# A change to a kernel

A Trainium2 kernel in Tile for eight cores. Each change is traced through the code before it is run; then its result is given, and at the end why.

## The inputs

From the reference program:

~~~python
kernel_name = 'mk_macaron_d1_jaxref_r8_aba1bb'
~~~

The reference program's inputs, by name, type and shape, before any split over the cores:

~~~text
L0_attn_x: bfloat16 [16, 256, 128]
L0_attn_w_q: bfloat16 [16, 128, 64]
L0_attn_w_k: bfloat16 [16, 128, 64]
L0_attn_w_v: bfloat16 [16, 128, 64]
L0_attn_w_o: bfloat16 [1024, 128]
L0_ffn_gate_weight: bfloat16 [8, 128]
L0_ffn_ln_gamma: bfloat16 [128]
L0_ffn_ln_beta: bfloat16 [128]
L0_ffn_wi: bfloat16 [8, 128, 512]
L0_ffn_wo: bfloat16 [8, 512, 128]
L0_ffn_conf_w1: bfloat16 [64, 128]
L0_ffn_conf_b1: bfloat16 [64]
L0_ffn_conf_w2: bfloat16 [1, 64]
L0_ffn_conf_b2: bfloat16 [1]
L0_ffn_comp_w: bfloat16 [1, 128]
L0_ffn_comp_b: bfloat16 [1]
~~~

## The kernel

This version passes the check below.

~~~python
import concourse.bass as bass
import concourse.tile as tile
from concourse import mybir
from concourse.masks import make_identity
F32 = mybir.dt.float32
BF = mybir.dt.bfloat16
F16 = mybir.dt.float16
ALU = mybir.AluOpType
ACTF = mybir.ActivationFunctionType
AX = mybir.AxisListType
EPS = 1e-5
NE = 8
CAP = 256
NSLOT = 1024
LIM = 128
RLO, RHI = 1e-30, 1e30
I32 = mybir.dt.int32
ALL = [list(range(8))]
def input_shard_spec():
    return {"L0_attn_x": (("core_a", "core_b", "hbm"), None, None)}
def kernel(tc, ins, outs):
    nc = tc.nc
    ins = {k: v[tuple(slice(None) for _ in v.shape)] for k, v in ins.items()}
    outs = [o[tuple(slice(None) for _ in o.shape)] for o in outs]
    V, S, T, G = nc.vector, nc.scalar, nc.tensor, nc.gpsimd
    with (
        tc.sbuf_pool(name="cst", bufs=1) as cst,
        tc.sbuf_pool(name="wk", bufs=1) as wk,
        tc.sbuf_pool(name="rot", bufs=2) as rot,
        tc.psum_pool(name="pa", bufs=2) as pa,
        tc.psum_pool(name="pb", bufs=4) as pb,
        tc.manual_schedule(engines={mybir.EngineType.PE, mybir.EngineType.Activation, mybir.EngineType.DVE}),
    ):
        def psA(dtype=F32, w=1024):
            return pa.tile([128, w], dtype, name="psA", tag="psA")
        def psB(dtype=F32, w=512):
            return pb.tile([128, w], dtype, name="psB", tag="psB")
        X = wk.tile([128, 4, 128], BF, name="X")
        gw = cst.tile([10, 128], BF, name="gw")
        nc.sync.dma_start(out=X[:].rearrange("p (b r) h -> p b r h", b=2),
                          in_=ins["L0_attn_x"].rearrange("b (p r) h -> p b r h", r=2))
        nc.scalar.dma_start(out=gw[0:8, :], in_=ins["L0_ffn_gate_weight"])
        nc.scalar.dma_start(out=gw[8:9, :], in_=ins["L0_ffn_ln_gamma"].rearrange("(o h) -> o h", o=1))
        nc.sync.dma_start(out=gw[9:10, :], in_=ins["L0_ffn_ln_beta"].rearrange("(o h) -> o h", o=1))
        WI = cst.tile([128, NE, 512], BF, name="WI")
        WO = cst.tile([128, NE, 4, 128], BF, name="WO")
        nc.sync.dma_start(out=WI[:], in_=ins["L0_ffn_wi"].rearrange("e h i -> h e i"))
        nc.sync.dma_start(out=WO[:], in_=ins["L0_ffn_wo"].rearrange("e (p c) h -> p e c h", c=4))
        WQ = cst.tile([128, 16, 64], BF, name="WQ")
        WK = cst.tile([128, 16, 64], BF, name="WK")
        WV = cst.tile([128, 16, 64], BF, name="WV")
        WP = cst.tile([128, 8, 128], BF, name="WP")
        nc.sync.dma_start(out=WQ[:], in_=ins["L0_attn_w_q"].rearrange("h d k -> d h k"))
        nc.sync.dma_start(out=WK[:], in_=ins["L0_attn_w_k"].rearrange("h d k -> d h k"))
        nc.sync.dma_start(out=WV[:], in_=ins["L0_attn_w_v"].rearrange("h d k -> d h k"))
        nc.sync.dma_start(out=WP[:], in_=ins["L0_attn_w_o"].rearrange("(c p) d -> p c d", p=128))
        WIv = WI[:].rearrange("h e (i c) -> h e i c", c=4)
        S.preload_act_table_set("natural_log_exp_and_others")
        ones = cst.tile([128, 512], BF, name="ones")
        V.memset(ones[:], 1.0)
        eps1 = cst.tile([128, 1], F32, name="eps1")
        V.memset(eps1[:], EPS)
        eps2 = cst.tile([128, 1], F32, name="eps2")
        V.memset(eps2[:], EPS * EPS)
        pid = V.partition_id()
        idb = cst.tile([128, 128], BF, name="idb")
        make_identity(nc, idb[:])
        tie = cst.tile([128, NE], F32, name="tie")
        G.iota(tie[:], pattern=[[1, NE]], base=0, channel_multiplier=0, allow_small_or_imprecise_dtypes=True)
        us = cst.tile([128, 128], BF, name="us")
        G.affine_select(out=us[:], in_=ones[:, 0:128], pattern=[[1, 128]], compare_op=ALU.is_gt, fill=0.0,
                        base=0, channel_multiplier=-1)
        ui = cst.tile([128, 128], BF, name="ui")
        G.affine_select(out=ui[:], in_=ones[:, 0:128], pattern=[[1, 128]], compare_op=ALU.is_ge, fill=0.0,
                        base=0, channel_multiplier=-1)
        class Moe:
            pass
        def warm(n, w=512):
            p = psB()
            for _ in range(n):
                T.matmul(p[:, 0:w], ones[:, 0:128], ones[:, 0:w], start=True, stop=True)
        def m_new(x, nm):
            M = Moe()
            M.x, M.nm = x, nm
            for f in ("st", "mv", "r", "nb", "xn", "xnT", "mx", "oh", "d", "rk", "slot", "base", "gk", "pl", "pr", "wt"):
                setattr(M, f, {})
            return M
        def tl(M, f, b, shape, dt=F32):
            if b in getattr(M, f):
                return getattr(M, f)[b]
            t = wk.tile(shape, dt, name=f"{M.nm}{f}{b}")
            getattr(M, f)[b] = t
            return t
        def m_stat(M, b, i):
            if i == 0:
                tl(M, "st", b, [128, 2, 6])
                tl(M, "mv", b, [128, 2, 2])
            V.bn_stats(out=M.st[b][:, i, :], in_=M.x[b][:, i, :])
            if i == 1:
                for k in range(2):
                    V.bn_aggr(out=M.mv[b][:, k, :], in_=M.st[b][:, k, :])
        def m_rs(M, b, two=True):
            w = 4 if two else 2
            a = wk.tile([128, w], F32, name=f"{M.nm}a{b}")
            if two:
                S.activation(a[:, 2:4], M.mv[b][:, :, 1], ACTF.Ln, scale=1.0 + EPS, bias=eps2[:])
            S.activation(a[:, 0:2], M.mv[b][:, :, 1], ACTF.Ln, bias=eps1[:])
            r = tl(M, "r", b, [128, w])
            S.activation(r[:], a[:], ACTF.Exp, scale=-0.5)
        def m_xn(M, b, engines):
            r, mv = M.r[b], M.mv[b]
            w = 2 if r.shape[1] == 4 else 0
            xn = tl(M, "xn", b, [128, 2, 128], BF)
            if "S" in engines:
                nb = tl(M, "nb", b, [128, 2])
                V.scalar_tensor_tensor(out=nb[:], in0=mv[:, :, 0], scalar=-1.0, in1=r[:, w:w + 2], op0=ALU.mult,
                                       op1=ALU.mult)
            for i in range(2):
                if engines[i] == "S":
                    S.activation(xn[:, i, :], M.x[b][:, i, :], ACTF.Identity, scale=r[:, w + i:w + i + 1],
                                 bias=nb[:, i:i + 1])
                else:
                    (V if engines[i] == "V" else G).tensor_scalar(
                        out=xn[:, i, :], in0=M.x[b][:, i, :], scalar1=mv[:, i, 0:1], scalar2=r[:, w + i:w + i + 1],
                        op0=ALU.subtract, op1=ALU.mult)
        def m_tr(M, b):
            pt = psB(BF, 1024)
            for i in range(2):
                T.transpose(pt[:, i * 128:(i + 1) * 128], M.xn[b][:, i, :], idb[:])
            xnT = tl(M, "xnT", b, [128, 256], BF)
            V.tensor_copy(xnT[:], pt[:, 0:256])
        def mm(o, l, rr, st=False, last=False):
            T.matmul(o, l, rr, start=st, stop=last, skip_group_check=True)
        def m_logit(M, b):
            pl = M.pl[b] = psB()
            for i, g in enumerate((bh, bl)):
                mm(pl[:, 0:16], ones[:, 0:128], g[:].rearrange("p j e -> p (j e)"), st=i == 0)
            for i in range(2):
                for g in (gh, gl):
                    mm(pl[:, 8 * i:8 * i + 8], M.xnT[b][:, i * 128:(i + 1) * 128], g[:], last=g is gl)
        def b8(t2):
            return t2.unsqueeze(2).to_broadcast([128, 2, 8])
        def be(t8):
            return t8.unsqueeze(1).to_broadcast([128, 2, 8])
        def m_top(M, b):
            L = M.pl[b][:, 0:16].rearrange("p (j e) -> p j e", j=2)
            mx = tl(M, "mx", b, [128, 2])
            V.tensor_reduce(out=mx[:], in_=L, axis=AX.X, op=ALU.max)
            oh = tl(M, "oh", b, [128, 2, 8], BF)
            V.tensor_tensor(out=oh[:], in0=L, in1=b8(mx[:]), op=ALU.is_ge)
            d = tl(M, "d", b, [128, 2, 8])
            V.tensor_tensor(out=d[:], in0=L, in1=b8(mx[:]), op=ALU.subtract)
        def m_rank(M, b):
            pr = M.pr[b] = psB()
            oh = M.oh[b]
            f = oh[:].rearrange("p j e -> p (j e)")
            mm(pr[:, 0:16], us[:], f, st=True)
            mm(pr[:, 0:8], us[:], oh[:, 1, :])
            mm(pr[:, 8:16], ui[:], oh[:, 0, :], last=b == 0)
            if b == 1:
                for q in range(2):
                    mm(pr[:, 0:16].rearrange("p (j e) -> p j e", j=2), ones[:, 0:128], be(M.oh[0][:, q, :]))
                for q in range(4):
                    mm(pr[:, 16:24], ones[:, 0:128], M.oh[q // 2][:, q % 2, :], last=q == 3)
        def m_slot(M, b):
            prv = M.pr[b][:, 0:16].rearrange("p (j e) -> p j e", j=2)
            ok = wk.tile([128, 2, 8], F32, name=f"{M.nm}ok{b}")
            V.scalar_tensor_tensor(out=ok[:], in0=prv, scalar=float(LIM), in1=M.oh[b][:], op0=ALU.is_lt, op1=ALU.mult)
            sl = wk.tile([128, 2, 8], F32, name=f"{M.nm}sl{b}")
            V.tensor_tensor(out=sl[:], in0=prv, in1=be(ebase[:]), op=ALU.add)
            V.tensor_tensor(out=sl[:], in0=sl[:], in1=ok[:], op=ALU.mult)
            slot = tl(M, "slot", b, [128, 2])
            V.tensor_reduce(out=slot[:], in_=sl[:], axis=AX.X, op=ALU.add)
            rk = tl(M, "rk", b, [128, 2, 8])
            V.tensor_copy(rk[:], prv)
        def m_base(M, b):
            hr = wk.tile([128, 2, 2], F32, name=f"{M.nm}hr{b}")
            G.tensor_scalar(out=hr[:, 0, :], in0=M.r[b][:, 0:2], scalar1=0.5, scalar2=1.0, op0=ALU.mult, op1=ALU.add)
            G.tensor_tensor(out=hr[:, 1, :], in0=M.mv[b][:, :, 0], in1=M.r[b][:, 0:2], op=ALU.mult)
            G.tensor_scalar(out=hr[:, 1, :], in0=hr[:, 1, :], scalar1=-0.5, scalar2=None, op0=ALU.mult)
            base = tl(M, "base", b, [128, 2, 128])
            for i in range(2):
                G.tensor_scalar(out=base[:, i, :], in0=M.x[b][:, i, :], scalar1=hr[:, 0, i:i + 1],
                                scalar2=hr[:, 1, i:i + 1], op0=ALU.mult, op1=ALU.add)
        def m_dsel(M, hf, j):
            V.tensor_scalar(out=M.D[:, hf, j, :], in0=iota[:, hf * 512:(hf + 1) * 512],
                            scalar1=M.slot[j // 2][:, j % 2:j % 2 + 1], scalar2=None, op0=ALU.is_equal)
        def second(M):
            r2 = wk.tile([128, 4, 8], F32, name="o_r2", tag="o_r2")
            for b in range(2):
                rb = r2[:, 2 * b:2 * b + 2, :]
                V.tensor_scalar(out=rb, in0=M.rk[b][:], scalar1=float(LIM - 1), scalar2=0.0, op0=ALU.subtract,
                                op1=ALU.max)
                V.tensor_tensor(out=rb, in0=rb, in1=M.oh[b][:], op=ALU.mult)
            with tc.For_i(0, NE, 1) as e:
                s2 = wk.tile([128, 4], F32, name="o_s2", tag="o_s2")
                V.tensor_copy(s2[:], r2[:, :, bass.ds(e, 1)].rearrange("p j o -> p (j o)"))
                D2 = wk.tile([128, 4, 128], BF, name="o_D2", tag="o_D2")
                p2 = psB()
                c2 = psB(BF, 1024)
                for j in range(4):
                    V.tensor_scalar(out=D2[:, j, :], in0=iota[:, 0:128], scalar1=s2[:, j:j + 1], scalar2=None,
                                    op0=ALU.is_equal)
                    T.matmul(p2[:, 0:128], M.xn[j // 2][:, j % 2, :], D2[:, j, :], start=j == 0, stop=j == 3)
                for j in range(4):
                    T.transpose(c2[:, j * 128:(j + 1) * 128], D2[:, j, :], idb[:])
                C2 = wk.tile([128, 512], BF, name="o_C2", tag="o_C2")
                V.tensor_copy(C2[:], c2[:, 0:512])
                X2 = wk.tile([128, 128], BF, name="o_X2", tag="o_X2")
                V.tensor_scalar(out=X2[:], in0=p2[:, 0:128], scalar1=gam, scalar2=bet, op0=ALU.mult, op1=ALU.add)
                wi2 = wk.tile([128, 512], BF, name="o_wi", tag="o_wi")
                V.tensor_copy(wi2[:], WI[:, bass.ds(e, 1), :].rearrange("h o i -> h (o i)"))
                wo2 = wk.tile([128, 4, 128], BF, name="o_wo", tag="o_wo")
                V.tensor_copy(wo2[:], WO[:, bass.ds(e, 1), :, :].rearrange("p o c h -> p (o c) h"))
                wi2v = wi2[:].rearrange("h (i c) -> h i c", c=4)
                h2 = psA()
                for c in range(4):
                    T.matmul(h2[:, c * 128:(c + 1) * 128], wi2v[:, :, c], X2[:], start=True, stop=True)
                H2 = wk.tile([128, 4, 128], BF, name="o_H2", tag="o_H2")
                S.activation(H2[:].rearrange("p c t -> p (c t)"), h2[:, 0:512], ACTF.Gelu)
                o2 = h2[:, 512:640]
                for c in range(4):
                    T.matmul(o2, H2[:, c, :], wo2[:, c, :], start=c == 0, stop=c == 3)
                e2 = wk.tile([128, 128], BF, name="o_e2", tag="o_e2")
                V.tensor_copy(e2[:], o2)
                q2 = psA()
                for j in range(4):
                    T.matmul(q2[:, j * 128:(j + 1) * 128], C2[:, j * 128:(j + 1) * 128], e2[:], start=True, stop=True)
                for j in range(4):
                    V.scalar_tensor_tensor(out=M.base[j // 2][:, j % 2, :], in0=q2[:, j * 128:(j + 1) * 128],
                                           scalar=M.gk[j // 2][:, j % 2:j % 2 + 1], in1=M.base[j // 2][:, j % 2, :], op0=ALU.mult, op1=ALU.add)
        def m_alloc(M):
            M.D = wk.tile([128, 2, 4, 512], BF, name="D", tag="D")
            M.XT = wk.tile([128, NSLOT], BF, name="XT", tag="XT")
            M.C = wk.tile([128, NE, 512], BF, name="C", tag="C")
        def m_main(M, emit, done, pre=None, last=False):
            nm = M.nm
            D, XT, C = M.D, M.XT, M.C
            cnt = wk.tile([128, 8], F32, name=nm + "cnt")
            S.copy(cnt[:], M.pr[1][:, 16:24])
            every = wk.tile([128, 8, 8], F32, name=nm + "every")
            with tc.collective(replica_groups=ALL, shared_outs=[every[:]], sems=1) as cc:
                (rs,) = cc.sems
                cc.remote_dma_broadcast_einops(every[:], cnt[:], remote_sem=rs, repeat="R p e -> S p R e")
                cc.wait_inc(rs, 16, acquire=[every[:]])
            for b in range(2):
                S.activation(M.d[b][:], M.d[b][:], ACTF.Exp)
            S.preload_act_table(ACTF.Gelu)
            s16 = wk.tile([128, 4], F16, name=nm + "s16")
            for b in range(2):
                S.copy(s16[:, 2 * b:2 * b + 2], M.slot[b][:])
            pds = [psB(), psB()]
            def disp(hf, j):
                T.matmul(pds[hf][:], M.xn[j // 2][:, j % 2, :], D[:, hf, j, :], start=j == 0, stop=j == 3)
            phs, eos, pos = {}, {}, {}
            def ffn1(k):
                ph = phs[k] = psA()
                for a in range(2):
                    e = 2 * k + a
                    for c in range(4):
                        o = a * 512 + c * 128
                        T.matmul(ph[:, o:o + 128], WIv[:, e, :, c], XT[:, e * 128:(e + 1) * 128],
                                 start=True, stop=True)
            Hs = {}
            def gelu(k):
                H = Hs[k] = rot.tile([128, 2, 4, 128], BF, name="H")
                S.activation(H[:].rearrange("p a c t -> p (a c t)"), phs[k][:], ACTF.Gelu)
            def ffn2(k):
                po = pos[k] = psB()
                for a in range(2):
                    for c in range(4):
                        T.matmul(po[:, a * 128:(a + 1) * 128], Hs[k][:, a, c, :], WO[:, 2 * k + a, c, :],
                                 start=c == 0, stop=c == 3)
            def evac(k):
                eo = eos[k] = rot.tile([128, 256], BF, name="eo")
                V.tensor_copy(eo[:], pos[k][:, 0:256])
            def onehots(k):
                for e in (2 * k, 2 * k + 1):
                    V.tensor_scalar(out=C[:, e, :], in0=bc[:], scalar1=pidx[:, e:e + 1], scalar2=None, op0=ALU.is_equal)
            for j in range(4):
                if (0, j) not in done:
                    m_dsel(M, 0, j)
            for j in range(4):
                disp(0, j)
            S.activation(XT[:, 0:512], pds[0][:], ACTF.Identity, scale=gam, bias=bet)
            for j in range(4):
                if (1, j) not in done:
                    m_dsel(M, 1, j)
            for j in range(4):
                disp(1, j)
            ffn1(0)
            gelu(0)
            V.tensor_scalar(out=XT[:, 512:1024], in0=pds[1][:], scalar1=gam, scalar2=bet, op0=ALU.mult, op1=ALU.add)
            ffn1(1)
            gelu(1)
            pbc = psB(F16, 1024)
            for j in range(4):
                T.transpose(pbc[:, j * 128:(j + 1) * 128], s16[:, j:j + 1].to_broadcast([128, 128]), id16[:])
            bc = wk.tile([128, 512], F16, name=nm + "bc")
            V.tensor_copy(bc[:], pbc[:, 0:512])
            if pre:
                pre()
            onehots(0)
            m_base(M, 0)
            m_base(M, 1)
            ffn1(2)
            gelu(2)
            ffn2(0)
            evac(0)
            onehots(1)
            pcs = [psB(), psB()]
            def comb(k):
                for j in range(4):
                    for a in range(2):
                        i = j % 2
                        T.matmul(pcs[j // 2][:, i * 128:(i + 1) * 128], C[:, 2 * k + a, j * 128:(j + 1) * 128],
                                 eos[k][:, a * 128:(a + 1) * 128], start=(k == 0 and a == 0 and i == 0),
                                 stop=(k == 3 and a == 1), skip_group_check=True)
            sm = wk.tile([128, 4], F32, name=nm + "sm")
            off = wk.tile([128, 8], F32, name=nm + "off")
            em = wk.tile([128, 8, 8], F32, name=nm + "em")
            wt = wk.tile([128, 4], F32, name=nm + "wt")
            cm = wk.tile([128, 1], F32, name=nm + "cm")
            flag = wk.tile([128, 1], I32, name=nm + "flag")
            grs = [wk.tile([128, 2, 8], F32, name=f"{nm}gr{b}") for b in range(2)]
            for b in range(2):
                V.tensor_reduce(out=sm[:, 2 * b:2 * b + 2], in_=M.d[b][:], axis=AX.X, op=ALU.add)
            V.tensor_reduce(out=cm[:], in_=cnt[:], axis=AX.X, op=ALU.max)
            ffn1(3)
            gelu(3)
            ffn2(1)
            comb(0)
            V.tensor_tensor(out=em[:], in0=every[:].rearrange("p r e -> p e r"),
                            in1=mask[:].unsqueeze(1).to_broadcast([128, 8, 8]), op=ALU.mult)
            V.reciprocal(wt[:], sm[:])
            evac(1)
            V.tensor_reduce(out=off[:], in_=em[:], axis=AX.X, op=ALU.add)
            V.tensor_scalar(out=flag[:], in0=cm[:], scalar1=float(LIM), scalar2=None, op0=ALU.is_gt)
            onehots(2)
            for b in range(2):
                V.tensor_tensor(out=grs[b][:], in0=M.rk[b][:], in1=be(off[:]), op=ALU.add)
            onehots(3)
            for b in range(2):
                V.scalar_tensor_tensor(out=grs[b][:], in0=grs[b][:], scalar=float(CAP), in1=M.oh[b][:],
                                       op0=ALU.is_lt, op1=ALU.mult)
            ffn2(2)
            comb(1)
            evac(2)
            for b in range(2):
                gk = tl(M, "gk", b, [128, 2])
                V.tensor_reduce(out=gk[:], in_=grs[b][:], axis=AX.X, op=ALU.add)
            for b in range(2):
                V.scalar_tensor_tensor(out=M.gk[b][:], in0=M.gk[b][:], scalar=0.5, in1=wt[:, 2 * b:2 * b + 2],
                                       op0=ALU.mult, op1=ALU.mult)
            comb(2)
            ffn2(3)
            evac(3)
            comb(3)
            more = nc.values_load(flag[0:1, 0:1], min_val=0, max_val=1)
            with tc.If(more > 0):
                second(M)
            if not last:
                S.preload_act_table_set("natural_log_exp_and_others")
            for b in range(2):
                for i in range(2):
                    emit(2 * b + i, pcs[b][:, i * 128:(i + 1) * 128], M.gk[b][:, i:i + 1], M.base[b][:, i, :])
        M1 = m_new([X[:, 0:2, :], X[:, 2:4, :]], "m1")
        for j in range(4):
            m_stat(M1, j // 2, j % 2)
        pgw = psB(BF, 1024)
        T.transpose(pgw[:, 0:10], gw[:], idb[0:10, 0:10])
        gate10 = cst.tile([128, 10], F32, name="gate10")
        S.copy(gate10[:], pgw[:, 0:10])
        gate, gam, bet = gate10[:, 0:8], gate10[:, 8:9], gate10[:, 9:10]
        gg = cst.tile([128, 8], F32, name="gg")
        G.tensor_scalar(out=gg[:], in0=gate, scalar1=gam, scalar2=None, op0=ALU.mult)
        gh = cst.tile([128, 8], BF, name="gh")
        gl = cst.tile([128, 8], BF, name="gl")
        G.tensor_copy(gh[:], gg[:])
        G.tensor_tensor(out=gl[:], in0=gg[:], in1=gh[:], op=ALU.subtract)
        bg = cst.tile([128, 8], F32, name="bg")
        G.tensor_scalar(out=bg[:], in0=gate, scalar1=bet, scalar2=None, op0=ALU.mult)
        G.tensor_scalar(out=tie[:], in0=tie[:], scalar1=-(2.0 ** -24), scalar2=None, op0=ALU.mult)
        G.tensor_tensor(out=bg[:], in0=bg[:], in1=tie[:], op=ALU.add)
        bh = cst.tile([128, 2, 8], BF, name="bh")
        bl = cst.tile([128, 2, 8], BF, name="bl")
        bgb = bg[:].unsqueeze(1).to_broadcast([128, 2, 8])
        G.tensor_copy(bh[:], bgb)
        G.tensor_tensor(out=bl[:], in0=bgb, in1=bh[:], op=ALU.subtract)
        m_rs(M1, 0)
        m_rs(M1, 1)
        ebase = cst.tile([128, NE], F32, name="ebase")
        G.iota(ebase[:], pattern=[[128, NE]], base=1, channel_multiplier=0, allow_small_or_imprecise_dtypes=True)
        iota = cst.tile([128, NSLOT], F16, name="iota")
        G.iota(iota[:], pattern=[[1, NSLOT]], base=1, channel_multiplier=0, allow_small_or_imprecise_dtypes=True)
        id16 = cst.tile([128, 128], F16, name="id16")
        G.tensor_copy(id16[:], idb[:])
        pidx = cst.tile([128, NE], F32, name="pidx")
        G.iota(pidx[:], pattern=[[128, NE]], base=1, channel_multiplier=1, allow_small_or_imprecise_dtypes=True)
        mtab = cst.tile([128, 8, 8], F32, name="mtab")
        G.memset(mtab[:], 1.0)
        G.affine_select(out=mtab[:], in_=mtab[:], pattern=[[1, 8], [-1, 8]], compare_op=ALU.is_gt, fill=0.0,
                        base=0, channel_multiplier=0)
        vaug = wk.tile([128, 4, 16, 65], BF, name="vaug")
        G.memset(vaug[:, :, :, 64:65], 1.0)
        m_xn(M1, 0, "VS")
        m_xn(M1, 1, "VS")
        warm(6)
        m_tr(M1, 0)
        m_tr(M1, 1)
        warm(1)
        m_logit(M1, 0)
        m_logit(M1, 1)
        m_top(M1, 0)
        m_top(M1, 1)
        warm(1)
        m_rank(M1, 0)
        m_rank(M1, 1)
        warm(3)
        m_slot(M1, 0)
        m_slot(M1, 1)
        m_alloc(M1)
        mask = cst.tile([128, 8], F32, name="mask")
        x1 = [wk.tile([128, 2, 128], F32, name=f"x1{b}") for b in range(2)]
        A = m_new(x1, "at")
        def emit1(j, pcj, wkj, basej):
            b, i = divmod(j, 2)
            V.scalar_tensor_tensor(out=x1[b][:, i, :], in0=pcj, scalar=wkj, in1=basej, op0=ALU.mult, op1=ALU.add)
            if i == 1:
                m_stat(A, b, 0)
                m_stat(A, b, 1)
                m_rs(A, b, two=False)
                if b == 0:
                    m_xn(A, 0, "VS")
        m_main(M1, emit1, (), pre=lambda: V.tensor_copy(
            mask[:], mtab[:, bass.ds(pid, 1), :].rearrange("p a r -> p (a r)")))
        base2 = {}
        x2 = [wk.tile([128, 2, 128], F32, name=f"x2{b}") for b in range(2)]
        QK = wk.tile([128, 16, 512], BF, name="QK")
        wqf = WQ[:].rearrange("d h k -> d (h k)")
        wkf = WK[:].rearrange("d h k -> d (h k)")
        wvf = WV[:].rearrange("d h k -> d (h k)")
        def a_base(b):
            hr = wk.tile([128, 2, 2], F32, name=f"athr{b}")
            G.tensor_scalar(out=hr[:, 0, :], in0=A.r[b][:, 0:2], scalar1=1.0, scalar2=None, op0=ALU.add)
            G.tensor_tensor(out=hr[:, 1, :], in0=A.mv[b][:, :, 0], in1=A.r[b][:, 0:2], op=ALU.mult)
            G.tensor_scalar(out=hr[:, 1, :], in0=hr[:, 1, :], scalar1=-1.0, scalar2=None, op0=ALU.mult)
            bs = base2[b] = wk.tile([128, 2, 128], F32, name=f"base2{b}")
            for i in range(2):
                G.tensor_scalar(out=bs[:, i, :], in0=x1[b][:, i, :], scalar1=hr[:, 0, i:i + 1],
                                scalar2=hr[:, 1, i:i + 1], op0=ALU.mult, op1=ALU.add)
        def vproj(j, hf):
            p = psB()
            T.matmul(p[:], A.xnT[j // 2][:, (j % 2) * 128:(j % 2 + 1) * 128], wvf[:, hf * 512:(hf + 1) * 512],
                     start=True, stop=True)
            S.copy(vaug[:, j, hf * 8:(hf + 1) * 8, 0:64], p[:].rearrange("p (h k) -> p h k", h=8))
        def qkproj(u):
            b, hp = divmod(u, 8)
            p = psB()
            for i, w in enumerate((wqf, wkf)):
                T.matmul(p[:, i * 256:(i + 1) * 256], w[:, hp * 128:(hp + 1) * 128], A.xnT[b][:], start=True, stop=True)
            V.tensor_copy(QK[:, u, :], p[:])
        PTs, zns, zts, paccs = {}, {}, {}, {}
        rcs = wk.tile([128, 16, 4], F32, name="rcs")
        def score(u):
            ps = psA()
            for mi in range(2):
                for a in range(2):
                    T.matmul(ps[:, a * 512 + mi * 256:a * 512 + mi * 256 + 256],
                             QK[64 * a:64 * a + 64, u, 256 + mi * 128:256 + mi * 128 + 128],
                             QK[64 * a:64 * a + 64, u, 0:256], start=True, stop=True)
            PT = PTs[u] = rot.tile([128, 2, 2, 256], BF, name="PT", bufs=3)
            S.activation(PT[:].rearrange("p a m q -> p (a m q)"), ps[:], ACTF.Exp, scale=0.125)
        def pv(u, mid=None):
            b, hp = divmod(u, 8)
            PT = PTs[u]
            pz = psB()
            for qt in range(2):
                for a in range(2):
                    o = (qt * 2 + a) * 65
                    for mi in range(2):
                        T.matmul(pz[:, o:o + 65], PT[:, a, mi, qt * 128:(qt + 1) * 128],
                                 vaug[:, 2 * b + mi, 2 * hp + a, :], start=mi == 0, stop=mi == 1)
            pzv = pz[:, 0:260].rearrange("p (g k) -> p g k", g=4)
            rc = rcs[:, u, :]
            V.reciprocal(rc, pzv[:, :, 64])
            if mid:
                mid()
            if hp % 2 == 0:
                zns[u // 2] = rot.tile([128, 2, 256], BF, name="zn", bufs=3)
            V.tensor_tensor(out=zns[u // 2][:, :, (hp % 2) * 128:(hp % 2 + 1) * 128].rearrange(
                                "p q (a k) -> p q a k", a=2),
                            in0=pzv[:, :, 0:64].rearrange("p (q a) k -> p q a k", q=2),
                            in1=rc.rearrange("p (q a) -> p q a", q=2).unsqueeze(3).to_broadcast([128, 2, 2, 64]),
                            op=ALU.mult)
        def ztr(g):
            pzt = psB(BF, 1024)
            for qt in range(2):
                for c in range(2):
                    T.transpose(pzt[:, (qt * 2 + c) * 128:(qt * 2 + c + 1) * 128],
                                zns[g][:, qt, c * 128:(c + 1) * 128], idb[:])
            zT = zts[g] = rot.tile([128, 512], BF, name="zT", bufs=2)
            V.tensor_copy(zT[:], pzt[:, 0:512])
        def zproj(g):
            b, k = divmod(g, 4)
            if k == 0:
                paccs[b] = psB()
            po = paccs[b]
            for qt in range(2):
                for c in range(2):
                    mm(po[:, qt * 128:(qt + 1) * 128], zts[g][:, (qt * 2 + c) * 128:(qt * 2 + c + 1) * 128],
                       WP[:, 2 * k + c, :], st=k == 0 and c == 0 and qt == 0, last=k == 3 and c == 1)
        M3 = m_new(x2, "m3")
        def zout(b):
            for i in range(2):
                V.tensor_tensor(out=x2[b][:, i, :], in0=paccs[b][:, i * 128:(i + 1) * 128], in1=base2[b][:, i, :],
                                op=ALU.add)
        def attn_max():
            QKF = QK[:].rearrange("p u t -> p (u t)")
            VF = vaug[:].rearrange("p j h k -> p j (h k)")
            Z2 = wk.tile([128, 4, 1024], BF, name="g_Z")
            with tc.For_i(0, 8, 1) as hp:
                qk = wk.tile([128, 2, 512], BF, name="g_q", tag="g_q")
                vd = wk.tile([128, 4, 130], BF, name="g_v", tag="g_v")
                for b in range(2):
                    V.tensor_copy(qk[:, b, :], QKF[:, bass.ds(hp * 512 + b * 4096, 512)])
                V.tensor_copy(vd[:], VF[:, :, bass.ds(hp * 130, 130)])
                for b in range(2):
                    for a in range(2):
                        for qt in range(2):
                            p = slice(64 * a, 64 * a + 64)
                            ps = psB()
                            T.matmul(ps[:, 0:256], qk[p, b, qt * 128:qt * 128 + 128],
                                     qk[p, b, 256:512], start=True, stop=True)
                            nm = wk.tile([128, 1], F32, name="g_nm", tag="g_nm")
                            V.tensor_reduce(out=nm[:], in_=ps[:, 0:256], axis=AX.X, op=ALU.max)
                            V.tensor_scalar(out=nm[:], in0=nm[:], scalar1=-0.125, scalar2=None, op0=ALU.mult)
                            P = wk.tile([128, 256], BF, name="g_P", tag="g_P")
                            S.activation(P[:], ps[:, 0:256], ACTF.Exp, scale=0.125, bias=nm[:])
                            pt = psB(BF, 1024)
                            for mi in range(2):
                                T.transpose(pt[:, mi * 128:(mi + 1) * 128], P[:, mi * 128:(mi + 1) * 128], idb[:])
                            PT = wk.tile([128, 256], BF, name="g_PT", tag="g_PT")
                            V.tensor_copy(PT[:], pt[:, 0:256])
                            pz = psB()
                            for mi in range(2):
                                T.matmul(pz[:, 0:65], PT[:, mi * 128:(mi + 1) * 128],
                                         vd[:, 2 * b + mi, a * 65:a * 65 + 65],
                                         start=mi == 0, stop=mi == 1)
                            rc = wk.tile([128, 1], F32, name="g_rc", tag="g_rc")
                            V.reciprocal(rc[:], pz[:, 64:65])
                            V.tensor_scalar(out=Z2[:, 2 * b + qt, bass.ds(hp * 128 + a * 64, 64)],
                                            in0=pz[:, 0:64], scalar1=rc[:], scalar2=None, op0=ALU.mult)
            for j in range(4):
                zt = wk.tile([128, 1024], BF, name="g_zt", tag="g_zt")
                pt = psB(BF, 1024)
                for c in range(8):
                    T.transpose(pt[:, c * 128:(c + 1) * 128], Z2[:, j, c * 128:(c + 1) * 128], idb[:])
                V.tensor_copy(zt[:], pt[:])
                po = psB()
                for c in range(8):
                    T.matmul(po[:, 0:128], zt[:, c * 128:(c + 1) * 128], WP[:, c, :], start=c == 0, stop=c == 7)
                V.tensor_tensor(out=x2[j // 2][:, j % 2, :], in0=po[:, 0:128], in1=base2[j // 2][:, j % 2, :], op=ALU.add)
        m_xn(A, 1, "GG")
        warm(2)
        m_tr(A, 0)
        qkproj(0)
        qkproj(1)
        vproj(0, 0)
        score(0)
        vproj(1, 0)
        qkproj(2)
        a_base(0)
        a_base(1)
        todo = {
            0: [lambda: vproj(0, 1)],
            1: [lambda: vproj(1, 1)],
            3: [lambda: m_tr(A, 1)],
            4: [lambda: vproj(2, 0)],
            5: [lambda: vproj(3, 0)],
            7: [lambda: vproj(2, 1)],
            8: [lambda: vproj(3, 1)],
            10: [lambda: zout(0), lambda: m_stat(M3, 0, 0), lambda: m_stat(M3, 0, 1)],
            11: [lambda: m_rs(M3, 0), lambda: m_xn(M3, 0, "GG"), lambda: m_base(M3, 0)],
            12: [lambda: m_tr(M3, 0)],
            13: [lambda: m_logit(M3, 0), lambda: m_top(M3, 0)],
            14: [lambda: m_rank(M3, 0), lambda: m_alloc(M3), lambda: m_slot(M3, 0)],
            15: [lambda: m_dsel(M3, 0, 0), lambda: m_dsel(M3, 0, 1)],
        }
        for u in range(16):
            if u + 1 < 16:
                score(u + 1)
            if u + 3 < 16:
                qkproj(u + 3)
            zt = (lambda: ztr((u - 3) // 2)) if u >= 3 and u % 2 == 1 else None
            if u > 0:
                pv(u - 1, zt)
            if u >= 4 and u % 2 == 0:
                zproj((u - 4) // 2)
            for f in todo.get(u, ()):
                f()
        pv(15)
        zproj(6)
        ztr(7)
        zproj(7)
        inr = wk.tile([128, 64], BF, name="inr")
        rcf = rcs[:].rearrange("p u g -> p (u g)")
        V.tensor_scalar(out=inr[:], in0=rcf, scalar1=RLO, scalar2=None, op0=ALU.is_ge)
        V.scalar_tensor_tensor(out=inr[:], in0=rcf, scalar=RHI, in1=inr[:], op0=ALU.is_le, op1=ALU.mult)
        pok = psB()
        T.matmul(pok[:, 0:64], ones[:, 0:128], inr[:], start=True, stop=True)
        lowest = wk.tile([128, 1], F32, name="lowest")
        V.tensor_reduce(out=lowest[:], in_=pok[:, 0:64], axis=AX.X, op=ALU.min)
        aflag = wk.tile([128, 1], I32, name="aflag")
        V.tensor_scalar(out=aflag[:], in0=lowest[:], scalar1=127.5, scalar2=None, op0=ALU.is_lt)
        zout(1)
        unsafe = nc.values_load(aflag[0:1, 0:1], min_val=0, max_val=1)
        again = [lambda: m_stat(M3, 0, 0), lambda: m_stat(M3, 0, 1), lambda: m_rs(M3, 0), lambda: m_xn(M3, 0, "GG"),
                 lambda: m_base(M3, 0), lambda: m_tr(M3, 0), lambda: m_logit(M3, 0), lambda: m_top(M3, 0),
                 lambda: m_rank(M3, 0), lambda: m_slot(M3, 0), lambda: m_dsel(M3, 0, 0), lambda: m_dsel(M3, 0, 1)]
        with tc.If(unsafe > 0):
            attn_max()
            for f in again:
                f()
        x3 = wk.tile([128, 4, 128], BF, name="x3")
        def emit3(j, pcj, wkj, basej):
            V.scalar_tensor_tensor(out=x3[:, j, :], in0=pcj, scalar=wkj, in1=basej, op0=ALU.mult, op1=ALU.add)
        m_stat(M3, 1, 0)
        m_stat(M3, 1, 1)
        m_rs(M3, 1)
        m_xn(M3, 1, "VS")
        warm(3)
        m_tr(M3, 1)
        warm(1)
        m_logit(M3, 1)
        m_top(M3, 1)
        warm(1)
        m_rank(M3, 1)
        warm(3)
        m_slot(M3, 1)
        m_main(M3, emit3, ((0, 0), (0, 1)), last=True)
        fin = wk.tile([128, 8, 512], BF, name="fin")
        with tc.collective(replica_groups=ALL, shared_outs=[fin[:]], sems=1) as cc:
            (rs,) = cc.sems
            cc.remote_dma_broadcast_einops(fin[:], x3[:].rearrange("p j h -> p (j h)"), remote_sem=rs,
                                           repeat="R p f -> S p R f")
            cc.wait_inc(rs, 16, acquire=[fin[:]])
        nc.sync.dma_start(out=outs[0].rearrange("(r b) (p a) h -> p r b (a h)", b=2, a=2),
                          in_=fin[:].rearrange("p r (b f) -> p r b f", b=2))
~~~

## The check

Each version is built for the chip and then run in the instruction-level simulator with its race detector on. The run must end, and the outputs must be finite and agree with the reference within bounds. A version can fail by a data race, a semaphore race, a deadlock, NaN or inf, wrong values, a read of memory that it has not written, or a refusal by the build. The simulator fills memory that was never written with NaN and refuses most reads of bytes that still belong to an earlier tile. Tile gives a tile its slot at its first write; tiles of one tag take their slots in the order in which the code first writes them, while other ready work may be reordered; a deadlock over slots is found when the kernel is built.

## Change 1, to the kernel above

~~~diff
--- before.py
+++ after.py
@@ -245,10 +245,10 @@
                 cc.wait_inc(rs, 16, acquire=[every[:]])
             for b in range(2):
                 S.activation(M.d[b][:], M.d[b][:], ACTF.Exp)
+            s16 = wk.tile([128, 4], F16, name=nm + "s16")
+            for b in range(2):
+                S.copy(s16[:, 2 * b:2 * b + 2], M.slot[b][:])
             S.preload_act_table(ACTF.Gelu)
-            s16 = wk.tile([128, 4], F16, name=nm + "s16")
-            for b in range(2):
-                S.copy(s16[:, 2 * b:2 * b + 2], M.slot[b][:])
             pds = [psB(), psB()]
             def disp(hf, j):
                 T.matmul(pds[hf][:], M.xn[j // 2][:, j % 2, :], D[:, hf, j, :], start=j == 0, stop=j == 3)
@@ -263,7 +263,7 @@
                                  start=True, stop=True)
             Hs = {}
             def gelu(k):
-                H = Hs[k] = rot.tile([128, 2, 4, 128], BF, name="H")
+                H = Hs[k] = rot.tile([128, 2, 4, 128], BF, name="H", bufs=3)
                 S.activation(H[:].rearrange("p a c t -> p (a c t)"), phs[k][:], ACTF.Gelu)
             def ffn2(k):
                 po = pos[k] = psB()
@@ -272,7 +272,7 @@
                         T.matmul(po[:, a * 128:(a + 1) * 128], Hs[k][:, a, c, :], WO[:, 2 * k + a, c, :],
                                  start=c == 0, stop=c == 3)
             def evac(k):
-                eo = eos[k] = rot.tile([128, 256], BF, name="eo")
+                eo = eos[k] = rot.tile([128, 256], BF, name="eo", bufs=3)
                 V.tensor_copy(eo[:], pos[k][:, 0:256])
             def onehots(k):
                 for e in (2 * k, 2 * k + 1):
@@ -288,26 +288,27 @@
                     m_dsel(M, 1, j)
             for j in range(4):
                 disp(1, j)
-            ffn1(0)
-            gelu(0)
             V.tensor_scalar(out=XT[:, 512:1024], in0=pds[1][:], scalar1=gam, scalar2=bet, op0=ALU.mult, op1=ALU.add)
-            ffn1(1)
-            gelu(1)
             pbc = psB(F16, 1024)
             for j in range(4):
                 T.transpose(pbc[:, j * 128:(j + 1) * 128], s16[:, j:j + 1].to_broadcast([128, 128]), id16[:])
+            ffn1(0)
+            gelu(0)
+            ffn1(1)
+            gelu(1)
             bc = wk.tile([128, 512], F16, name=nm + "bc")
             V.tensor_copy(bc[:], pbc[:, 0:512])
             if pre:
                 pre()
             onehots(0)
-            m_base(M, 0)
-            m_base(M, 1)
+            for b in range(2):
+                if b not in M.base:
+                    m_base(M, b)
             ffn1(2)
             gelu(2)
             ffn2(0)
+            onehots(1)
             evac(0)
-            onehots(1)
             pcs = [psB(), psB()]
             def comb(k):
                 for j in range(4):
@@ -333,10 +334,10 @@
             V.tensor_tensor(out=em[:], in0=every[:].rearrange("p r e -> p e r"),
                             in1=mask[:].unsqueeze(1).to_broadcast([128, 8, 8]), op=ALU.mult)
             V.reciprocal(wt[:], sm[:])
+            onehots(2)
             evac(1)
             V.tensor_reduce(out=off[:], in_=em[:], axis=AX.X, op=ALU.add)
             V.tensor_scalar(out=flag[:], in0=cm[:], scalar1=float(LIM), scalar2=None, op0=ALU.is_gt)
-            onehots(2)
             for b in range(2):
                 V.tensor_tensor(out=grs[b][:], in0=M.rk[b][:], in1=be(off[:]), op=ALU.add)
             onehots(3)
@@ -346,6 +347,7 @@
             ffn2(2)
             comb(1)
             evac(2)
+            ffn2(3)
             for b in range(2):
                 gk = tl(M, "gk", b, [128, 2])
                 V.tensor_reduce(out=gk[:], in_=grs[b][:], axis=AX.X, op=ALU.add)
@@ -353,7 +355,6 @@
                 V.scalar_tensor_tensor(out=M.gk[b][:], in0=M.gk[b][:], scalar=0.5, in1=wt[:, 2 * b:2 * b + 2],
                                        op0=ALU.mult, op1=ALU.mult)
             comb(2)
-            ffn2(3)
             evac(3)
             comb(3)
             more = nc.values_load(flag[0:1, 0:1], min_val=0, max_val=1)
@@ -581,11 +582,10 @@
             7: [lambda: vproj(2, 1)],
             8: [lambda: vproj(3, 1)],
             10: [lambda: zout(0), lambda: m_stat(M3, 0, 0), lambda: m_stat(M3, 0, 1)],
-            11: [lambda: m_rs(M3, 0), lambda: m_xn(M3, 0, "GG"), lambda: m_base(M3, 0)],
-            12: [lambda: m_tr(M3, 0)],
-            13: [lambda: m_logit(M3, 0), lambda: m_top(M3, 0)],
-            14: [lambda: m_rank(M3, 0), lambda: m_alloc(M3), lambda: m_slot(M3, 0)],
-            15: [lambda: m_dsel(M3, 0, 0), lambda: m_dsel(M3, 0, 1)],
+            11: [lambda: m_rs(M3, 0), lambda: m_xn(M3, 0, "SG"), lambda: m_base(M3, 0)],
+            13: [lambda: m_tr(M3, 0), lambda: m_alloc(M3)],
+            14: [lambda: m_logit(M3, 0), lambda: m_top(M3, 0)],
+            15: [lambda: m_rank(M3, 0)],
         }
         for u in range(16):
             if u + 1 < 16:
@@ -599,45 +599,61 @@
                 zproj((u - 4) // 2)
             for f in todo.get(u, ()):
                 f()
+        inr = wk.tile([128, 64], BF, name="inr")
+        aflag = wk.tile([128, 1], I32, name="aflag")
+        def in_range():
+            rcf = rcs[:].rearrange("p u g -> p (u g)")
+            V.tensor_scalar(out=inr[:], in0=rcf, scalar1=RLO, scalar2=None, op0=ALU.is_ge)
+            V.scalar_tensor_tensor(out=inr[:], in0=rcf, scalar=RHI, in1=inr[:], op0=ALU.is_le, op1=ALU.mult)
         pv(15)
         zproj(6)
+        warm(2)
+        m_slot(M3, 0)
         ztr(7)
+        in_range()
+        warm(1)
         zproj(7)
-        inr = wk.tile([128, 64], BF, name="inr")
-        rcf = rcs[:].rearrange("p u g -> p (u g)")
-        V.tensor_scalar(out=inr[:], in0=rcf, scalar1=RLO, scalar2=None, op0=ALU.is_ge)
-        V.scalar_tensor_tensor(out=inr[:], in0=rcf, scalar=RHI, in1=inr[:], op0=ALU.is_le, op1=ALU.mult)
+        zout(1)
+        m_dsel(M3, 0, 0)
         pok = psB()
         T.matmul(pok[:, 0:64], ones[:, 0:128], inr[:], start=True, stop=True)
-        lowest = wk.tile([128, 1], F32, name="lowest")
-        V.tensor_reduce(out=lowest[:], in_=pok[:, 0:64], axis=AX.X, op=ALU.min)
-        aflag = wk.tile([128, 1], I32, name="aflag")
-        V.tensor_scalar(out=aflag[:], in0=lowest[:], scalar1=127.5, scalar2=None, op0=ALU.is_lt)
-        zout(1)
-        unsafe = nc.values_load(aflag[0:1, 0:1], min_val=0, max_val=1)
-        again = [lambda: m_stat(M3, 0, 0), lambda: m_stat(M3, 0, 1), lambda: m_rs(M3, 0), lambda: m_xn(M3, 0, "GG"),
-                 lambda: m_base(M3, 0), lambda: m_tr(M3, 0), lambda: m_logit(M3, 0), lambda: m_top(M3, 0),
-                 lambda: m_rank(M3, 0), lambda: m_slot(M3, 0), lambda: m_dsel(M3, 0, 0), lambda: m_dsel(M3, 0, 1)]
-        with tc.If(unsafe > 0):
-            attn_max()
-            for f in again:
-                f()
-        x3 = wk.tile([128, 4, 128], BF, name="x3")
-        def emit3(j, pcj, wkj, basej):
-            V.scalar_tensor_tensor(out=x3[:, j, :], in0=pcj, scalar=wkj, in1=basej, op0=ALU.mult, op1=ALU.add)
+        warm(3)
         m_stat(M3, 1, 0)
         m_stat(M3, 1, 1)
         m_rs(M3, 1)
+        lowest = wk.tile([128, 1], F32, name="lowest")
+        V.tensor_reduce(out=lowest[:], in_=pok[:, 0:64], axis=AX.X, op=ALU.min)
+        m_dsel(M3, 0, 1)
+        V.tensor_scalar(out=aflag[:], in0=lowest[:], scalar1=127.5, scalar2=None, op0=ALU.is_lt)
         m_xn(M3, 1, "VS")
-        warm(3)
+        warm(4)
         m_tr(M3, 1)
         warm(1)
         m_logit(M3, 1)
         m_top(M3, 1)
-        warm(1)
+        warm(2)
         m_rank(M3, 1)
-        warm(3)
         m_slot(M3, 1)
+        warm(2)
+        unsafe = nc.values_load(aflag[0:1, 0:1], min_val=0, max_val=1)
+        with tc.If(unsafe > 0):
+            attn_max()
+            for b in range(2):
+                m_stat(M3, b, 0)
+                m_stat(M3, b, 1)
+                m_rs(M3, b)
+                m_xn(M3, b, "SG")
+                m_tr(M3, b)
+                m_logit(M3, b)
+                m_top(M3, b)
+                m_rank(M3, b)
+                m_slot(M3, b)
+            m_base(M3, 0)
+            m_dsel(M3, 0, 0)
+            m_dsel(M3, 0, 1)
+        x3 = wk.tile([128, 4, 128], BF, name="x3")
+        def emit3(j, pcj, wkj, basej):
+            V.scalar_tensor_tensor(out=x3[:, j, :], in0=pcj, scalar=wkj, in1=basej, op0=ALU.mult, op1=ALU.add)
         m_main(M3, emit3, ((0, 0), (0, 1)), last=True)
         fin = wk.tile([128, 8, 512], BF, name="fin")
         with tc.collective(replica_groups=ALL, shared_outs=[fin[:]], sems=1) as cc:
~~~

### Trace

1. The hunks, in order.
   - `s16` copies move ahead of `S.preload_act_table(ACTF.Gelu)` (tile `s16`, ScalarE).
   - `H` and `eo` get `bufs=3` (SBUF, pool `rot`).
   - The `XT[:, 512:1024]` evacuation and the `pbc` transposes move ahead of `ffn1(0)`. `m_base` runs only if `b not in M.base`. `onehots(1)` goes before `evac(0)` (tags psA, psB; tiles `XT`, `C`).
   - `onehots(2)` goes before `evac(1)`, and `ffn2(3)` before `comb(2)` (tag psB).
   - The `todo` table: `m_xn(M3, 0, "SG")`; `m_tr` with `m_alloc` at 13; logits at 14; `m_rank` at 15 (psB, `D`, `XT`, `C`).
   - The tail: `in_range`, more `warm` calls, `m_slot(M3, 0)` after the loop, and `zout(1)` earlier. The second-half routing moves before the `If`, and the `If` now recomputes both halves (psB, `M.pl`, `M.pr`, `aflag`).

2. `s16` and the table. `S.copy(s16[...], M.slot[b][:])` reads `slot`, written by `m_slot` before `m_main`. The two copies now stand between the Exp activations and the Gelu load. The Trainium skill's page "ScalarE: Activation LUTs" says copy and identity appear in every set, so the order is harmless. Closed.

3. `H` and `eo` with three slots. H0, H1 and H2 fill the slots; `gelu(3)` is H3 and needs H0, whose reader `ffn2(0)` stands before it on TensorE. eo3 needs eo0, read by `comb(0)`, which precedes `evac(3)`. Growth per partition for `H` and `eo` is 2048 + 512 = 2560 bytes. No cycle.

4. `XT`. `ffn1(0)` and `ffn1(1)` read columns 0:256 and 256:512, written by `S.activation(XT[:, 0:512], ...)` before them. `ffn1(2)` reads 512:768, written by the VectorE evacuation, also earlier. The moved lines keep every writer ahead of its reader.

5. psB slots in `m_main`: four. The first writes come as pds0, pds1, pbc, po0, po1, pcs0, pcs1, po2, po3. po1 is fifth and waits for a slot such as pds0's, already evacuated to `XT`. pcs0 and pcs1 need pds1's and pbc's, read by the second `XT` write and the `bc` copy. po2 needs po0, freed by `evac(0)`. po3 needs po1, freed by `evac(1)`, which VectorE reaches without any result of `ffn2(3)`. Could `ffn2(3)` before `comb(2)` overfill? Live then are pcs0, pcs1, po2 and po3, exactly four. In `second`, po2 and po3 are already evacuated, which leaves two for `p2` and `c2`. No deadlock here.

6. `m_base`. For M1, `M.base` is empty, so both halves run. For M3, `base[0]` comes from `todo[11]`, and on the fallback from `m_base(M3, 0)` inside the `If`; `base[1]` is first made in `m_main`, after the `If`. Both are written before `emit3` in either case.

7. `m_xn(M3, 0, "SG")`. The `"S"` branch makes `nb` by `V.scalar_tensor_tensor`; with `r` four wide, `w = 2`, and both `r[:, 2:4]` and `mv` are written by `m_rs` and `m_stat`. `nb` is allocated through `tl` outside the `If`. Column 0 is on ScalarE and column 1 on GpSimd, all in SBUF, which is legal.

8. psB in the tail. At u = 15 `m_rank(M3, 0)` leaves pr0 live and paccs[1] is live. `pv(15)` takes a third slot, `warm(2)` a fourth. `m_slot(M3, 0)` then frees pr0, and `ztr(7)` takes a slot released by pz or by warm. `pok` is written after `zproj(7)` and `zout(1)` and is read by `lowest`. VectorE meets no read that waits on a later tile. `inr` and `aflag` are written before use: `in_range()` precedes the `pok` matmul, and `aflag` precedes `values_load`. `rcs` is complete after `pv(15)`.

9. The `If`. Question: which names does the block rebind in Python, and who reads them afterwards? `tl` returns cached tiles for `st`, `mv`, `r`, `nb`, `xn`, `xnT`, `mx`, `oh`, `d`, `slot` and `rk`, so those keep their earlier bytes when the branch is skipped. But `m_logit` has `pl = M.pl[b] = psB()` and `m_rank` has `pr = M.pr[b] = psB()`, which bind a fresh tile at every call. In the old block only b = 0 was redone, and `M.pr[0]` had no reader after it. The new loop `for b in range(2)` also calls `m_rank(M3, 1)`.

10. The reader is in `m_main`, after the `If`: `S.copy(cnt[:], M.pr[1][:, 16:24])`. Python runs the block's body once whatever `unsafe` is, so `M.pr[1]` now names the tile whose only writers, the `mm` calls of the block's `m_rank(M3, 1)`, stand inside `tc.If(unsafe > 0)`. The older tile, written unconditionally before the `If`, has `m_slot(M3, 1)` as last reader.

11. Is the branch taken? `unsafe` is 1 only if some reciprocal lies outside 1e-30 to 1e30. For ordinary inputs the sums of exponentials lie far inside, `pok` is 128 everywhere, 128 < 127.5 is false, and the block is skipped. At run time nothing then writes the tile that `cnt` reads.

12. What lies there? Count psB from old pr1 as 0: `warm(2)` is 1; `attn_max` has 8 × 3 + 4 × 2 = 32, up to 33; half 0 takes 34 to 36; half 1 takes 37, 38, and new pr1 as 39. Were slots dealt in turn, 39 mod 4 = 3, the slot of index -1, the `warm(2)` before `m_rank(M3, 1)`, filled with 128.0. Slot choice may differ, but any slot still holds an earlier tile's data, since the conditional first write never happened. The simulator refuses such a read.

13. Were it let through, `cnt` = 128 for all experts would give `off` of 256 from the third core in the mask's order on, so `rk + off < 256` drops its tokens: wrong values. That comes after the read itself.

14. Forecast: the earlier moves close. The fault met first is the ScalarE read of `M.pr[1][:, 16:24]`, bound to a tile written only in the skipped branch; it occurs on every schedule with ordinary inputs. A refused stale read is likeliest, with wrong values next, and a build refusal of a tile used outside its block less likely.

Verdict before the run: it reads memory that it has not written, or goes out of bounds (chance of passing: 6 in 100).

### Result

The version read memory that it had not written, or went out of bounds.

~~~text
concourse.bass_interp.WorkerFailure: Worker process crashed during simulation: 1 (exit code 1), 2 (exit code 1), 3 (exit code 1), 4 (exit code 1), 5 (exit code 1), 6 (exit code 1), 7 (exit code 1), 8 (exit code 1)
Worker 1 raised RuntimeError: Attempt to read data for psum tensor psB_1598 (id: 149) accessed memory that's potentially conflicting with
- psB_1254 (line 37, id: 110)
(The other workers' errors are in this exception's `raised`, and on stderr.)
~~~

## Trying a fix

Steps 9 and 10 found this fault: likely psB_1598 is the rebound M.pr[1], read by the cnt copy, and psB_1254 the earlier tile still holding its bytes. Counts must reach SBUF on both paths; m_slot, which already caches slot and rk, can cache them too.

~~~diff
--- before.py
+++ after.py
@@ -83,5 +83,5 @@
             M = Moe()
             M.x, M.nm = x, nm
-            for f in ("st", "mv", "r", "nb", "xn", "xnT", "mx", "oh", "d", "rk", "slot", "base", "gk", "pl", "pr", "wt"):
+            for f in ("st", "mv", "r", "nb", "xn", "xnT", "mx", "oh", "d", "rk", "slot", "base", "gk", "pl", "pr", "wt", "cnt"):
                 setattr(M, f, {})
             return M
@@ -174,4 +174,7 @@
             rk = tl(M, "rk", b, [128, 2, 8])
             V.tensor_copy(rk[:], prv)
+            if b == 1:
+                cnt = tl(M, "cnt", b, [128, 8])
+                S.copy(cnt[:], M.pr[b][:, 16:24])
         def m_base(M, b):
             hr = wk.tile([128, 2, 2], F32, name=f"{M.nm}hr{b}")
@@ -237,6 +240,5 @@
             nm = M.nm
             D, XT, C = M.D, M.XT, M.C
-            cnt = wk.tile([128, 8], F32, name=nm + "cnt")
-            S.copy(cnt[:], M.pr[1][:, 16:24])
+            cnt = M.cnt[1]
             every = wk.tile([128, 8, 8], F32, name=nm + "every")
             with tc.collective(replica_groups=ALL, shared_outs=[every[:]], sems=1) as cc:
~~~

The unconditional m_slot(M3, 1) writes the cached cnt tile before the If, and the fallback rewrites that same tile. No PSUM tile then crosses the If, so skipping it leaves valid counts. SBUF use stays equal: one 32-byte tile per routing replaces another. The copy adds a psB reader, but it stands right behind `m_slot`'s other reads of that tile, and its matmuls already precede it, so no slot cycle appears. The second m_main has not yet run, and a race hidden there remains the main risk. Chance of passing: 91 in 100.

The patched version passed the check.

The run confirms that the counts, cached in SBUF before the `If` and rewritten inside it, remove the refused read, and that the second `m_main` now completes. It cures the fault and keeps every hunk of the change, though no run tested a hunk alone. The ordinary path does not run the fallback, and the patched version was not run on a chip. `M.pl` is rebound the same way, but nothing after the block reads it.

## Why change 1 failed

Tracing binds a field to the tile of the last call traced, also when that call stands in a branch that is skipped at run time. A read after the `If` therefore needs a tile that is written on both paths. This follows from `pr = M.pr[b] = psB()` in the code. The rule that most reads of bytes still belonging to an earlier tile are refused comes from the check's text.

The first kernel's block redid half 0 only, and its `m_rank(M3, 1)` stood after the block, so `M.pr[1]` had an unconditional writer.

On a chip the old counts would likely still lie there, so values could survive by luck of the slot (not run).

The trace in hindsight. The forecast was right. Steps 9 to 11 decided it: the rebinding, the unconditional `cnt` read, the skipped branch. Step 12's counts hold (32 tiles in `attn_max`, new `pr` at 39). Its conditional slot guess does not: "the slot of index -1, the `warm(2)`", "filled with 128.0". The ids differ by 149 - 110 = 39, so the conflicting tile is likely index 0, the old `pr`, with the true counts. Step 13's "wrong values" rested on that guess and likely falls with it. The failing run settles that the build accepts a tile written only inside the block and read after it, a doubt of step 14. The slot and deadlock closings agree with the patched version, which passes and leaves those orders of psB tiles as they were.

To carry over. When code that binds a fresh tile to a Python field moves into, or is repeated inside, a runtime `If`, check every later read of that field: tracing rebinds it even when the branch is skipped. Fields cached as `tl` does keep their earlier tile, if one was made and written before the `If`.
